# A change to a kernel

A Trainium2 kernel in Tile for eight cores. Each change is traced through the code before it is run; then its result is given, and at the end why.

## The inputs

From the reference program:

~~~python
kernel_name = 'mk_macaron_d1_jaxref_r8_7b21a2'
_drawn_inputs = setup_float32
def setup_float32(seed: int=0):
    np.random.seed(seed)
    _w = jnp.asarray
    def _L0_attn_setup():
        import jax, jax.numpy as jnp
        import numpy as np
        HIDDEN = 256
        N_HEADS = 16
        N_KV_HEADS = 4
        HEAD_DIM = 128
        THETA = 10000.0
        MASK_NEG = -2.3819763e+38
        def apply_rotary_emb(x, theta=THETA):
            B, S, H, D = x.shape
            half = D // 2
            freqs = 1.0 / theta ** (jnp.arange(0, D, 2, dtype=jnp.float32) / D)
            ang = jnp.arange(S, dtype=jnp.float32)[:, None] * freqs[None, :]
            cos = jnp.cos(ang)[None, :, None, :]
            sin = jnp.sin(ang)[None, :, None, :]
            xf = x.astype(jnp.float32)
            x1, x2 = (xf[..., :half], xf[..., half:])
            real = x1 * cos - x2 * sin
            imag = x1 * sin + x2 * cos
            return jnp.concatenate([real, imag], axis=-1).astype(x.dtype)
        key = jax.random.key(0)
        k1, k2, k3 = jax.random.split(key, 3)
        B, S = (2, 256)
        lim_qkv = 1.0 / np.sqrt(HIDDEN)
        lim_o = 1.0 / np.sqrt(N_HEADS * HEAD_DIM)
        x = jax.random.normal(k1, (B, S, HIDDEN), dtype=jnp.float32)
        Wqkv = jax.random.uniform(k2, (HIDDEN, (N_HEADS + 2 * N_KV_HEADS) * HEAD_DIM), minval=-lim_qkv, maxval=lim_qkv, dtype=jnp.float32)
        Wo = jax.random.uniform(k3, (N_HEADS * HEAD_DIM, HIDDEN), minval=-lim_o, maxval=lim_o, dtype=jnp.float32)
        return {'x': x, 'Wqkv': Wqkv, 'Wo': Wo}
    _L0_attn_in = _L0_attn_setup()
    def _L0_ffn_setup():
        import jax, jax.numpy as jnp
        import numpy as np
        B, T, D, F, E, K = (2, 128, 256, 96, 16, 2)
        key = jax.random.key(0)
        k0, k1, k2, k3, k4 = jax.random.split(key, 5)
        scale = 0.02
        return {'x': jax.random.normal(k0, (B, T, D), dtype=jnp.float32), 'router_w': jax.random.normal(k1, (D, E), dtype=jnp.float32) * scale, 'gate_w': jax.random.normal(k2, (E, D, F), dtype=jnp.float32) * scale, 'up_w': jax.random.normal(k3, (E, D, F), dtype=jnp.float32) * scale, 'down_w': jax.random.normal(k4, (E, F, D), dtype=jnp.float32) * scale}
    _L0_ffn_in = _L0_ffn_setup()
    _d = {'L0_attn_x': _L0_attn_in['x'], 'L0_attn_Wqkv': _L0_attn_in['Wqkv'], 'L0_attn_Wo': _L0_attn_in['Wo'], 'L0_ffn_router_w': _L0_ffn_in['router_w'], 'L0_ffn_gate_w': _L0_ffn_in['gate_w'], 'L0_ffn_up_w': _L0_ffn_in['up_w'], 'L0_ffn_down_w': _L0_ffn_in['down_w']}
    _x0 = _d['L0_attn_x']
    _d['L0_attn_x'] = jax.random.normal(jax.random.fold_in(jax.random.key(0), 1), (4, 512, 256), dtype=_x0.dtype)
    del _x0
    return _d
def setup_float32(seed=0):
    import zlib
    import numpy as np
    out = dict(_drawn_inputs(seed))
    spreads = {}
    factors = {'L0_ffn_router_w': 8.0,
     'L0_ffn_gate_w': 7.789,
     'L0_ffn_up_w': 7.719,
     'L0_ffn_down_w': 7.69}
    for name, (base, spread) in spreads.items():
        noise = np.random.default_rng([zlib.crc32(name.encode()), seed]).standard_normal(out[name].shape)
        drawn = base * np.exp(spread * noise) if base else spread * noise
        out[name] = jnp.asarray(drawn.astype(out[name].dtype))
    for name, factor in factors.items():
        out[name] = (out[name] * factor).astype(out[name].dtype)
    return out
def setup_inputs():
    return {k: jnp.asarray(v).astype(jnp.bfloat16) for k, v in setup_float32(0).items()}
~~~

## The kernel

This version passes the check below.

~~~python
import numpy as np
import ml_dtypes
from concourse import mybir, bass
from concourse.libnrt import PhysicalAddress
import concourse.replica_groups as rg
dt = mybir.dt
A = mybir.ActivationFunctionType
OP = mybir.AluOpType
F32, F16, BF = dt.float32, dt.float16, dt.bfloat16
PSUM = bass.MemoryType.PSUM
ENG = mybir.EngineType
def input_shard_spec():
    return {"L0_attn_x": (("core_a", "core_b"), None, None)}
def _tables():
    half = 64
    fr = 1.0 / 10000.0 ** (np.arange(0, 128, 2, dtype=np.float64) / 128)
    cs = np.zeros((2, 128, 2, 256), np.float32)
    bias = np.zeros((2, 128, 2), np.float32)
    for h in range(2):
        pos = np.concatenate([h * 128 + np.arange(128), (3 - h) * 128 + np.arange(128)])
        ang = (pos[None, :].astype(np.float32) * fr[:, None].astype(np.float32)).astype(np.float64)
        c, s = np.cos(ang), np.sin(ang)
        cs[h, :half, 0] = c
        cs[h, half:, 0] = c
        cs[h, :half, 1] = -s
        cs[h, half:, 1] = s
        bias[h, :, 0] = 0.0 if h == 1 else -1e30
        bias[h, :, 1] = 0.0 if h == 0 else -1e30
    sel = np.zeros((32, 4, 128), np.float32)
    for j in range(4):
        for p in range(128):
            e = 4 * j + p // 32
            sel[e, j, p] = 0.25
            sel[16 + e, j, p] = 0.25
    perm = np.zeros((128, 128), np.float32)
    for d in range(128):
        perm[(d + 64) % 128, d] = 1.0
    return (cs.astype(ml_dtypes.bfloat16), bias, sel.astype(np.float16), np.eye(128, dtype=np.float16),
            perm.astype(ml_dtypes.bfloat16))
def kernel(tc, ins, outs):
    nc = tc.nc
    x = ins["L0_attn_x"]
    wqkv_d, wo_d = ins["L0_attn_Wqkv"], ins["L0_attn_Wo"]
    rw_d, gw_d, uw_d, dw_d = (ins["L0_ffn_" + n] for n in ("router_w", "gate_w", "up_w", "down_w"))
    out = outs[0]
    cs_n, bias_n, sel_n, id_n, perm_n = _tables()
    cs_d = nc.inline_tensor(cs_n, name="rope_cs")
    bias_d = nc.inline_tensor(bias_n, name="part_bias")
    sel_d = nc.inline_tensor(sel_n, name="sel_tab")
    perm_d = nc.inline_tensor(perm_n, name="perm_tab")
    id_d = nc.inline_tensor(id_n, name="ident_tab")
    from contextlib import ExitStack
    with ExitStack() as es:
        cst = es.enter_context(tc.tile_pool(name="cst", bufs=1))
        sm = es.enter_context(tc.tile_pool(name="sm", bufs=4))
        wk = es.enter_context(tc.tile_pool(name="wk", bufs=3))
        ps = es.enter_context(tc.tile_pool(name="ps", bufs=6, space=PSUM))
        pa = es.enter_context(tc.tile_pool(name="pa", bufs=1, space=PSUM))
        gw = cst.tile([128, 2, 1536], BF, name="gw")
        uw = cst.tile([128, 2, 1536], BF, name="uw")
        def load_gu(eng, w, wd, j, k):
            eng.dma_start(out=w[:, k, j * 384:(j + 1) * 384].rearrange("d (e f) -> d e f", e=4),
                          in_=wd[4 * j:4 * j + 4, k * 128:(k + 1) * 128, :].rearrange("e d f -> d e f"))
        pid = nc.sync.partition_id()
        hh = pid % 2
        xb = cst.tile([128, 2, 256], BF, name="xb")
        nc.sync.dma_start(out=xb[:, 0, :], in_=x[0, bass.ds(hh * 128, 128), :])
        nc.sync.dma_start(out=xb[:, 1, :], in_=x[0, bass.ds((3 - hh) * 128, 128), :])
        ident = cst.tile([128, 128], F16, name="ident")
        nc.scalar.dma_start(out=ident[:], in_=id_d[:])
        load_gu(nc.scalar, gw, gw_d, 0, 0)
        load_gu(nc.scalar, gw, gw_d, 0, 1)
        load_gu(nc.scalar, uw, uw_d, 0, 0)
        load_gu(nc.scalar, uw, uw_d, 0, 1)
        rw = cst.tile([128, 2, 16], BF, name="rw")
        nc.sync.dma_start(out=rw[:], in_=rw_d.rearrange("(k p) e -> p k e", p=128))
        sel = cst.tile([32, 4, 128], F16, name="sel")
        nc.sync.dma_start(out=sel[:], in_=sel_d[:])
        for j in range(1, 4):
            for (w, wd) in ((gw, gw_d), (uw, uw_d)):
                for k in range(2):
                    load_gu(nc.sync, w, wd, j, k)
        dw = cst.tile([128, 12, 256], BF, name="dw")
        nc.sync.dma_start(out=dw[:].rearrange("p (j c) d -> p j c d", c=3),
                          in_=dw_d.rearrange("e f d -> (e f) d").rearrange("(j p c) d -> p j c d", j=4, c=3))
        wqkv = cst.tile([128, 2, 3072], BF, name="wqkv")
        wsrc = wqkv_d.rearrange("(k p) f -> p k f", p=128)
        nc.sync.dma_start(out=wqkv[:, :, 2048:3072], in_=wsrc[:, :, 2048:3072])
        cs = cst.tile([128, 2, 256], BF, name="cs")
        nc.sync.dma_start(out=cs[:], in_=cs_d[bass.ds(hh, 1)].rearrange("o p a t -> (o p) a t"))
        pb = cst.tile([128, 2], F32, name="pb")
        nc.sync.dma_start(out=pb[:], in_=bias_d[bass.ds(hh, 1)].rearrange("o p a -> (o p) a"))
        perm = cst.tile([128, 128], BF, name="perm")
        nc.sync.dma_start(out=perm[:], in_=perm_d[:])
        nc.sync.dma_start(out=wqkv[:, :, 0:2048], in_=wsrc[:, :, 0:2048])
        wo = cst.tile([128, 16, 256], BF, name="wo")
        nc.sync.dma_start(out=wo[:], in_=wo_d.rearrange("(h p) d -> p h d", p=128))
        nhalf = cst.tile([128, 1], F32, name="nhalf")
        nc.gpsimd.memset(nhalf[:], -0.5)
        dmy = cst.tile([128, 1], F32, name="dmy")
        nc.scalar.activation(dmy[:], nhalf[:], A.Silu)
        gat = [cst.tile([128, 8, 256], BF, name="gat%d" % t) for t in range(2)]
        for t in range(2):
            nc.gpsimd.memset(gat[t][:], 0.0)
        kv = cst.tile([128, 2056], BF, name="kv")
        kvp = cst.tile([128, 2056], BF, name="kvp")
        kT = kv[:, 0:1024].rearrange("p (g t) -> p g t", g=4)
        vA = kv[:, 1024:2056].rearrange("p (t g d) -> p t g d", t=2, g=4)
        kTp = kvp[:, 0:1024].rearrange("p (g t) -> p g t", g=4)
        vAp = kvp[:, 1024:2056].rearrange("p (t g d) -> p t g d", t=2, g=4)
        for t in range(2):
            nc.vector.memset(vA[:, t, :, 128:129], 1.0)
        def mm(tag="mm", shape=(128, 512), d=F32, name="mm"):
            return ps.tile(list(shape), d, name=name, tag="mm")
        def tsl(t):
            return slice(t * 128, (t + 1) * 128)
        def ln(xin):
            st = sm.tile([128, 6], F32, name="st")
            nc.vector.bn_stats(st[:], xin)
            mv = sm.tile([128, 2], F32, name="mv")
            nc.vector.bn_aggr(mv[:], st[:])
            ve = sm.tile([128, 1], F32, name="ve")
            nc.vector.tensor_scalar(ve[:], mv[:, 1:2], 1e-5, None, OP.add)
            rs = sm.tile([128, 1], F32, name="rs")
            nc.gpsimd.tensor_tensor(rs[:], ve[:], nhalf[:], op=OP.pow)
            hi = wk.tile([128, 256], F16, name="hi")
            nc.vector.tensor_scalar(hi[:], xin, mv[:, 0:1], rs[:], OP.subtract, OP.mult)
            return mv, rs, hi
        def tpose(src, xT, t, cp):
            tp = mm(shape=(128, 2, 128), d=F16, name="tp")
            for k in range(2):
                nc.tensor.transpose(tp[:, k], src[:, k * 128:(k + 1) * 128], ident[:])
            cp(xT[:, :, tsl(t)], tp[:])
        class Moe:
            def __init__(self, nm):
                self.xT = cst.tile([128, 2, 256], F16, name="xT" + nm)
                self.lT = cst.tile([128, 2, 256], F16, name="lT" + nm)
                self.cT = cst.tile([32, 256], F16, name="cT" + nm)
                self.cb = cst.tile([128, 4, 256], F32, name="cb" + nm)
                self.hs = [cst.tile([128, 2, 256], F16, name="h%d%s" % (p, nm)) for p in range(6)]
                self.gu = {}
                self.su = {}
                self.l = {}
            def ln_hi(self, xin, t):
                self.l[t] = (xin,) + ln(xin)
            def t_hi(self, t):
                tpose(self.l[t][3], self.xT, t, nc.vector.tensor_copy)
            def lo(self, t):
                xin, mv, rs, hi = self.l[t]
                xn = wk.tile([128, 256], F32, name="xn")
                nc.vector.tensor_scalar(xn[:], xin, mv[:, 0:1], rs[:], OP.subtract, OP.mult)
                lo = wk.tile([128, 256], F16, name="lo")
                nc.vector.tensor_tensor(lo[:], xn[:], hi[:], op=OP.subtract)
                tpose(lo, self.lT, t, nc.scalar.copy)
            def router(self, t):
                lg = mm(shape=(128, 16), name="lg")
                i = 0
                for src in (self.xT, self.lT):
                    for k in range(2):
                        nc.tensor.matmul(lg[:], src[:, k, tsl(t)], rw[:, k], start=i == 0, stop=i == 3)
                        i += 1
                m8 = sm.tile([128, 8], F32, name="m8")
                nc.vector.max(m8[:], lg[:])
                nm_ = sm.tile([128, 1], F32, name="nmid")
                nc.vector.tensor_scalar(nm_[:], m8[:, 0:1], m8[:, 1:2], -0.5, OP.add, OP.mult)
                th = sm.tile([128, 16], F32, name="th")
                nc.scalar.activation(th[:], lg[:], A.Tanh, bias=nm_[:])
                mk = sm.tile([128, 16], F32, name="mk")
                nc.vector.tensor_scalar(mk[:], lg[:], m8[:, 1:2], None, OP.is_ge)
                c = sm.tile([128, 16], F32, name="c")
                nc.vector.scalar_tensor_tensor(c[:], th[:], 1.0, mk[:], OP.add, OP.mult)
                ch = sm.tile([128, 32], F16, name="ch")
                nc.vector.tensor_copy(ch[:, 0:16], c[:])
                nc.vector.tensor_tensor(ch[:, 16:32], c[:], ch[:, 0:16], op=OP.subtract)
                self.l[t] = ch
            def ctr(self, t):
                ct = mm(shape=(32, 128), d=F16, name="ct")
                nc.tensor.transpose(ct[:], self.l[t][:], ident[:])
                nc.vector.tensor_copy(self.cT[:, tsl(t)], ct[:])
            def cbm(self):
                for jj in range(2):
                    cp = mm(shape=(128, 2, 256), name="cp")
                    for i in range(2):
                        nc.tensor.matmul(cp[:, i], sel[:, 2 * jj + i], self.cT[:], start=True, stop=True)
                    nc.scalar.copy(self.cb[:, 2 * jj:2 * jj + 2], cp[:])
            def gum(self, p, cols=slice(0, 256)):
                if p not in self.gu:
                    self.gu[p] = (mm(shape=(128, 2, 256), name="gp"), mm(shape=(128, 2, 256), name="up"))
                gp, up = self.gu[p]
                for (acc, w) in ((gp, gw), (up, uw)):
                    for i in range(2):
                        j, c = divmod(2 * p + i, 3)
                        for k in range(2):
                            nc.tensor.matmul(acc[:, i, cols], w[:, k, j * 384 + c:j * 384 + c + 382:3],
                                             self.xT[:, k, cols], start=k == 0, stop=k == 1)
            def act(self, p):
                gp, up = self.gu[p]
                s = wk.tile([128, 2, 256], F32, name="s")
                nc.scalar.activation(s[:], gp[:], A.Silu)
                su = wk.tile([128, 2, 256], F32, name="su", bufs=6)
                nc.vector.tensor_tensor(su[:], s[:], up[:], op=OP.mult)
                self.su[p] = su
            def hm(self, p):
                j0, j1 = (2 * p) // 3, (2 * p + 1) // 3
                cb = self.cb[:, j0:j0 + 1].broadcast_to([128, 2, 256]) if j0 == j1 else self.cb[:, j0:j0 + 2]
                eng = nc.gpsimd if p in (0, 2, 3) else nc.vector
                eng.tensor_tensor(self.hs[p][:], self.su[p][:], cb, op=OP.mult)
            def down(self, y, t, prange, first, last):
                for p in prange:
                    for i in range(2):
                        nc.tensor.matmul(y[:], self.hs[p][:, i, tsl(t)], dw[:, 2 * p + i],
                                         start=(p == first and i == 0), stop=(p == last and i == 1))
        y0s = [None, None]
        def ytile(t):
            return pa.tile([128, 256], F32, name="y%d" % t)
        es.enter_context(tc.manual_schedule(engines={ENG.PE}))
        x1 = cst.tile([128, 2, 256], F32, name="x1")
        aT = cst.tile([128, 2, 256], F16, name="aT")
        m = Moe("a")
        for t in range(2):
            m.ln_hi(xb[:, t], t)
        for t in range(2):
            m.t_hi(t)
        def moe_rest(m, fin):
            m.gum(2); m.act(2)
            for t in range(2):
                m.ctr(t)
            m.gum(3); m.act(3)
            m.cbm()
            for p in range(4):
                m.hm(p)
            m.gum(4); m.act(4); m.hm(4)
            m.gum(5); m.act(5); m.hm(5)
            y0, y1 = ytile(0), ytile(1)
            m.down(y0, 0, range(0, 5), 0, 5)
            m.down(y1, 1, range(0, 4), 0, 5)
            m.down(y0, 0, [5], 0, 5)
            fin(0, y0)
            m.down(y1, 1, [4, 5], 0, 5)
            fin(1, y1)
        m.gum(0); m.act(0)
        for t in range(2):
            m.lo(t)
        m.gum(1); m.act(1)
        for t in range(2):
            m.router(t)
        lns = {}
        def fin1(t, y):
            nc.vector.tensor_tensor(x1[:, t], y[:], xb[:, t], op=OP.add)
            lns[t] = ln(x1[:, t])
        moe_rest(m, fin1)
        nc.scalar.activation(dmy[:], dmy[:], A.Exp)
        groups = [list(range(8))]
        def target(base, r):
            return PhysicalAddress.from_phys(rg.logical_to_physical_core_id(base + r))
        kraw = cst.tile([128, 4, 256], BF, name="kraw")
        for t in range(2):
            tpose(lns[t][2], aT, t, nc.vector.tensor_copy)
            kp = mm(shape=(128, 4, 128), name="kp")
            for g in range(4):
                for k in range(2):
                    c0 = 2048 + g * 128
                    nc.tensor.matmul(kp[:, g], wqkv[:, k, c0:c0 + 128], aT[:, k, tsl(t)], start=k == 0, stop=k == 1)
            nc.scalar.copy(kraw[:, :, tsl(t)], kp[:])
            vp = mm(shape=(128, 4, 128), name="vp")
            for k in range(2):
                nc.tensor.matmul(vp[:], aT[:, k, tsl(t)], wqkv[:, k, 2560:3072], start=k == 0, stop=k == 1)
            nc.scalar.copy(vA[:, t, :, 0:128], vp[:])
            rp = mm(shape=(128, 4, 128), name="rp")
            nc.tensor.matmul(rp[:], perm[:], kraw[:, :, tsl(t)], start=True, stop=True)
            kc = wk.tile([128, 4, 128], BF, name="kc")
            ks = wk.tile([128, 4, 128], BF, name="ks")
            nc.vector.tensor_tensor(kc[:], kraw[:, :, tsl(t)], cs[:, 0:1, tsl(t)].broadcast_to([128, 4, 128]), op=OP.mult)
            nc.vector.tensor_tensor(ks[:], rp[:], cs[:, 1:2, tsl(t)].broadcast_to([128, 4, 128]), op=OP.mult)
            nc.vector.tensor_tensor(kT[:, :, tsl(t)], kc[:], ks[:], op=OP.add)
        qTs = [cst.tile([128, 4, 256], BF, name="qT%d" % g) for g in range(4)]
        def qproj(g):
            raw = wk.tile([128, 4, 256], BF, name="raw", bufs=4)
            rot = wk.tile([128, 4, 256], BF, name="rot", bufs=4)
            for a in range(0, 4, 2):
                qp = mm(shape=(128, 2, 256), name="qp")
                for i in range(2):
                    for k in range(2):
                        c0 = g * 512 + (a + i) * 128
                        nc.tensor.matmul(qp[:, i], wqkv[:, k, c0:c0 + 128], aT[:, k], start=k == 0, stop=k == 1)
                nc.scalar.copy(raw[:, a:a + 2], qp[:])
            nc.sync.dma_start(out=rot[0:64], in_=raw[64:128])
            nc.sync.dma_start(out=rot[64:128], in_=raw[0:64])
            qc = wk.tile([128, 4, 256], BF, name="qc")
            qs = wk.tile([128, 4, 256], BF, name="qs")
            nc.vector.tensor_tensor(qc[:], raw[:], cs[:, 0:1].broadcast_to([128, 4, 256]), op=OP.mult)
            nc.vector.tensor_tensor(qs[:], rot[:], cs[:, 1:2].broadcast_to([128, 4, 256]), op=OP.mult)
            nc.vector.tensor_tensor(qTs[g][:], qc[:], qs[:], op=OP.add)
        for g in range(4):
            qproj(g)
        atT = cst.tile([128, 16, 256], BF, name="atT")
        ob = cst.tile([128, 2, 256], BF, name="ob")
        SC = 128.0 ** -0.5
        with tc.collective(replica_groups=groups, shared_outs=[kvp[:], gat[0][:], gat[1][:]], sems=3) as cc:
            for arm in tc.SwitchCoreId([ENG.Pool], n=128):
                me = arm.logical % 8
                d = target(arm.logical - me, me ^ 1)
                cc.remote_dma(out_ap=kvp[:], in_ap=kv[:], pid=d.pnc, routing_id=d.rid,
                              dma_engine_mask=rg.get_dma_mask_from_physical(arm.pa.phys, d.phys),
                              remote_sem=cc.sems[0])
            cc.wait_inc(cc.sems[0], 16, acquire=[kvp[:]])
            BL = [(kT, vA, 0, 0, True, None), (kT, vA, 0, 1, False, None), (kT, vA, 1, 1, True, None),
                  (kTp, vAp, 0, 0, False, 0), (kTp, vAp, 0, 1, False, None), (kTp, vAp, 1, 1, False, 1)]
            pts, ans = {}, {}
            def S(g, n):
                kk, vv, bi, t, diag, bcol = BL[n]
                sp = mm(shape=(128, 4, 128), name="sp")
                nc.tensor.matmul(sp[:], kk[:, g, tsl(bi)], qTs[g][:, :, tsl(t)], start=True, stop=True)
                pt = wk.tile([128, 4, 128], BF, name="pt", bufs=14)
                if bcol is None:
                    nc.scalar.activation(pt[:], sp[:], A.Exp, scale=SC)
                else:
                    nc.scalar.activation(pt[:], sp[:], A.Exp, scale=SC, bias=pb[:, bcol:bcol + 1])
                if diag:
                    nc.gpsimd.affine_select(out=pt[:], in_=pt[:], pattern=[[0, 4], [1, 128]],
                                            compare_op=OP.is_ge, fill=0.0, base=0, channel_multiplier=-1)
                pts[g, n] = pt
            def AV(g, t, jp):
                if jp == 0:
                    ans[g, t] = wk.tile([128, 4, 128], F16, name="an", bufs=4)
                an = ans[g, t]
                ns = [n for n in range(6) if BL[n][3] == t]
                op = mm(shape=(128, 2, 129), name="op")
                for j in range(2):
                    for i, n in enumerate(ns):
                        nc.tensor.matmul(op[:, j], pts[g, n][:, 2 * jp + j], BL[n][1][:, BL[n][2], g],
                                         start=i == 0, stop=i == len(ns) - 1)
                rl = sm.tile([128, 2, 1], F32, name="rl")
                nc.vector.reciprocal(rl[:], op[:, :, 128:129])
                nc.vector.tensor_tensor(an[:, 2 * jp:2 * jp + 2], op[:, :, 0:128],
                                        rl[:].broadcast_to([128, 2, 128]), op=OP.mult)
            def T(g, t):
                tp = mm(shape=(128, 4, 128), d=F16, name="tp2")
                for j in range(4):
                    nc.tensor.transpose(tp[:, j], ans[g, t][:, j], ident[:])
                (nc.vector.tensor_copy if t == 0 else nc.scalar.copy)(atT[:, 4 * g:4 * g + 4, tsl(t)], tp[:])
            yo = {}
            def O(t, hs):
                if t not in yo:
                    yo[t] = ytile(t)
                for h in hs:
                    nc.tensor.matmul(yo[t][:], atT[:, h, tsl(t)], wo[:, h], start=h == 0, stop=h == 15)
            for g in range(4):
                fill = [] if g == 0 else [lambda g=g: AV(g - 1, 0, 0), lambda g=g: AV(g - 1, 0, 1),
                                          lambda g=g: AV(g - 1, 1, 0), lambda g=g: T(g - 1, 0),
                                          lambda g=g: AV(g - 1, 1, 1)]
                for n in range(6):
                    S(g, n)
                    if n == 0 and g >= 2:
                        T(g - 2, 1)
                    if n < len(fill):
                        fill[n]()
            T(2, 1)
            AV(3, 0, 0)
            AV(3, 0, 1)
            O(0, range(0, 5))
            AV(3, 1, 0)
            AV(3, 1, 1)
            T(3, 0)
            O(0, range(5, 12))
            T(3, 1)
            O(0, range(12, 16))
            nc.scalar.activation(dmy[:], dmy[:], A.Silu)
            x2 = cst.tile([128, 2, 256], F32, name="x2")
            m = Moe("b")
            nc.vector.tensor_tensor(x2[:, 0], yo[0][:], x1[:, 0], op=OP.add)
            m.ln_hi(x2[:, 0], 0)
            O(1, range(0, 16))
            nc.vector.tensor_tensor(x2[:, 1], yo[1][:], x1[:, 1], op=OP.add)
            m.ln_hi(x2[:, 1], 1)
            m.t_hi(0)
            m.gum(0, tsl(0))
            m.gum(1, tsl(0))
            m.t_hi(1)
            m.gum(0, tsl(1)); m.act(0)
            for t in range(2):
                m.lo(t)
            m.gum(1, tsl(1)); m.act(1)
            for t in range(2):
                m.router(t)
            def fin2(t, y):
                nc.vector.tensor_tensor(ob[:, t], y[:], x2[:, t], op=OP.add)
                nc.vector.tensor_copy(gat[t][:, t], ob[:, t])
                for arm in tc.SwitchCoreId([ENG.Pool], n=128):
                    me = arm.logical % 8
                    base = arm.logical - me
                    if me == 0:
                        tot = 0
                        for r in range(1, 8):
                            mk = rg.get_dma_mask_from_physical(target(base, r).phys, arm.pa.phys)
                            tot += bin(mk).count("1")
                        cc.wait_inc(cc.sems[1 + t], tot, acquire=[gat[t][:]])
                    else:
                        d = target(base, 0)
                        mk = rg.get_dma_mask_from_physical(arm.pa.phys, d.phys)
                        b, h = me // 2, me % 2
                        cc.remote_dma(out_ap=gat[t][:, 2 * b + (h if t == 0 else 1 - h)], in_ap=ob[:, t],
                                      pid=d.pnc, routing_id=d.rid, dma_engine_mask=mk, remote_sem=cc.sems[1 + t])
                for i in range(2):
                    eng = nc.sync if i == 0 else nc.scalar
                    eng.dma_start(out=out.rearrange("b (k p) d -> p k b d", p=128)[:, 2 * t + i],
                                  in_=gat[t][:, i::2])
            moe_rest(m, fin2)
~~~

## The check

Each version is built for the chip and then run in the instruction-level simulator with its race detector on. The run must end, and the outputs must be finite and agree with the reference within bounds. A version can fail by a data race, a semaphore race, a deadlock, NaN or inf, wrong values, a read of memory that it has not written, or a refusal by the build. The simulator fills memory that was never written with NaN and refuses most reads of bytes that still belong to an earlier tile. Tile gives a tile its slot at its first write; tiles of one tag take their slots in the order in which the code first writes them, while other ready work may be reordered; a deadlock over slots is found when the kernel is built. The race detector takes semaphore waits and drains, with what follows from them, as order. Queue order serves between TensorE's matmuls and transposes, except in the row-tile case below; on another engine it does not order a compute instruction's write after an earlier compute instruction's read, whatever the distance. It also counts as data races, when nothing orders them, two engines on one PSUM bank and 32-partition quadrant, reads included; two matmuls from different row tiles of one tiling mode into one bank and quadrant; and two Pool instructions in which different Q7 cores both read or both write the same 16 partitions, the cores being counted from each operand's start partition. A wait on an engine's compute instruction covers its earlier compute instructions. Most reads of SBUF or PSUM bytes last written under another tensor's name are refused, padding included.

## Change 1, to the kernel above

~~~diff
--- before.py
+++ after.py
@@ -54,24 +54,23 @@
         cst = es.enter_context(tc.tile_pool(name="cst", bufs=1))
         sm = es.enter_context(tc.tile_pool(name="sm", bufs=4))
         wk = es.enter_context(tc.tile_pool(name="wk", bufs=3))
-        ps = es.enter_context(tc.tile_pool(name="ps", bufs=6, space=PSUM))
-        pa = es.enter_context(tc.tile_pool(name="pa", bufs=1, space=PSUM))
+        ps = es.enter_context(tc.tile_pool(name="ps", bufs=8, space=PSUM))
         gw = cst.tile([128, 2, 1536], BF, name="gw")
         uw = cst.tile([128, 2, 1536], BF, name="uw")
         def load_gu(eng, w, wd, j, k):
             eng.dma_start(out=w[:, k, j * 384:(j + 1) * 384].rearrange("d (e f) -> d e f", e=4),
                           in_=wd[4 * j:4 * j + 4, k * 128:(k + 1) * 128, :].rearrange("e d f -> d e f"))
-        pid = nc.sync.partition_id()
-        hh = pid % 2
-        xb = cst.tile([128, 2, 256], BF, name="xb")
-        nc.sync.dma_start(out=xb[:, 0, :], in_=x[0, bass.ds(hh * 128, 128), :])
-        nc.sync.dma_start(out=xb[:, 1, :], in_=x[0, bass.ds((3 - hh) * 128, 128), :])
         ident = cst.tile([128, 128], F16, name="ident")
         nc.scalar.dma_start(out=ident[:], in_=id_d[:])
         load_gu(nc.scalar, gw, gw_d, 0, 0)
-        load_gu(nc.scalar, gw, gw_d, 0, 1)
-        load_gu(nc.scalar, uw, uw_d, 0, 0)
-        load_gu(nc.scalar, uw, uw_d, 0, 1)
+        xb = cst.tile([128, 2, 256], BF, name="xb")
+        hh = nc.sync.partition_id() % 2
+        ha = nc.scalar.partition_id() % 2
+        nc.sync.dma_start(out=xb[:, 0, :], in_=x[0, bass.ds(hh * 128, 128), :])
+        nc.scalar.dma_start(out=xb[:, 1, :], in_=x[0, bass.ds((3 - ha) * 128, 128), :])
+        load_gu(nc.sync, gw, gw_d, 0, 1)
+        load_gu(nc.sync, uw, uw_d, 0, 0)
+        load_gu(nc.sync, uw, uw_d, 0, 1)
         rw = cst.tile([128, 2, 16], BF, name="rw")
         nc.sync.dma_start(out=rw[:], in_=rw_d.rearrange("(k p) e -> p k e", p=128))
         sel = cst.tile([32, 4, 128], F16, name="sel")
@@ -95,13 +94,11 @@
         nc.sync.dma_start(out=wqkv[:, :, 0:2048], in_=wsrc[:, :, 0:2048])
         wo = cst.tile([128, 16, 256], BF, name="wo")
         nc.sync.dma_start(out=wo[:], in_=wo_d.rearrange("(h p) d -> p h d", p=128))
-        nhalf = cst.tile([128, 1], F32, name="nhalf")
+        nhalf = cst.tile([128, 2], F32, name="nhalf")
         nc.gpsimd.memset(nhalf[:], -0.5)
         dmy = cst.tile([128, 1], F32, name="dmy")
-        nc.scalar.activation(dmy[:], nhalf[:], A.Silu)
+        nc.scalar.activation(dmy[:], nhalf[:, 0:1], A.Silu)
         gat = [cst.tile([128, 8, 256], BF, name="gat%d" % t) for t in range(2)]
-        for t in range(2):
-            nc.gpsimd.memset(gat[t][:], 0.0)
         kv = cst.tile([128, 2056], BF, name="kv")
         kvp = cst.tile([128, 2056], BF, name="kvp")
         kT = kv[:, 0:1024].rearrange("p (g t) -> p g t", g=4)
@@ -114,18 +111,23 @@
             return ps.tile(list(shape), d, name=name, tag="mm")
         def tsl(t):
             return slice(t * 128, (t + 1) * 128)
-        def ln(xin):
-            st = sm.tile([128, 6], F32, name="st")
-            nc.vector.bn_stats(st[:], xin)
-            mv = sm.tile([128, 2], F32, name="mv")
-            nc.vector.bn_aggr(mv[:], st[:])
-            ve = sm.tile([128, 1], F32, name="ve")
-            nc.vector.tensor_scalar(ve[:], mv[:, 1:2], 1e-5, None, OP.add)
-            rs = sm.tile([128, 1], F32, name="rs")
-            nc.gpsimd.tensor_tensor(rs[:], ve[:], nhalf[:], op=OP.pow)
+        def ln_a(xins):
+            n = len(xins)
+            mv = sm.tile([128, n, 2], F32, name="mv%d" % n)
+            for i, xin in enumerate(xins):
+                st = sm.tile([128, 6], F32, name="st")
+                nc.vector.bn_stats(st[:], xin)
+                nc.vector.bn_aggr(mv[:, i], st[:])
+            ve = sm.tile([128, n, 1], F32, name="ve%d" % n)
+            nc.vector.tensor_scalar(ve[:], mv[:, :, 1:2], 1e-5, None, OP.add)
+            rs = sm.tile([128, n, 1], F32, name="rs%d" % n)
+            nc.gpsimd.tensor_tensor(rs[:], ve[:], nhalf[:, 0:n].rearrange("p (n o) -> p n o", o=1), op=OP.pow)
+            return [(xin, mv[:, i, 0:1], rs[:, i]) for i, xin in enumerate(xins)]
+        def ln_b(l):
+            xin, mu, rs = l
             hi = wk.tile([128, 256], F16, name="hi")
-            nc.vector.tensor_scalar(hi[:], xin, mv[:, 0:1], rs[:], OP.subtract, OP.mult)
-            return mv, rs, hi
+            nc.vector.tensor_scalar(hi[:], xin, mu, rs, OP.subtract, OP.mult)
+            return l + (hi,)
         def tpose(src, xT, t, cp):
             tp = mm(shape=(128, 2, 128), d=F16, name="tp")
             for k in range(2):
@@ -141,42 +143,50 @@
                 self.gu = {}
                 self.su = {}
                 self.l = {}
-            def ln_hi(self, xin, t):
-                self.l[t] = (xin,) + ln(xin)
             def t_hi(self, t):
                 tpose(self.l[t][3], self.xT, t, nc.vector.tensor_copy)
             def lo(self, t):
-                xin, mv, rs, hi = self.l[t]
+                xin, mu, rs, hi = self.l[t]
                 xn = wk.tile([128, 256], F32, name="xn")
-                nc.vector.tensor_scalar(xn[:], xin, mv[:, 0:1], rs[:], OP.subtract, OP.mult)
+                nc.vector.tensor_scalar(xn[:], xin, mu, rs, OP.subtract, OP.mult)
                 lo = wk.tile([128, 256], F16, name="lo")
                 nc.vector.tensor_tensor(lo[:], xn[:], hi[:], op=OP.subtract)
-                tpose(lo, self.lT, t, nc.scalar.copy)
-            def router(self, t):
-                lg = mm(shape=(128, 16), name="lg")
-                i = 0
-                for src in (self.xT, self.lT):
-                    for k in range(2):
-                        nc.tensor.matmul(lg[:], src[:, k, tsl(t)], rw[:, k], start=i == 0, stop=i == 3)
-                        i += 1
-                m8 = sm.tile([128, 8], F32, name="m8")
-                nc.vector.max(m8[:], lg[:])
-                nm_ = sm.tile([128, 1], F32, name="nmid")
-                nc.vector.tensor_scalar(nm_[:], m8[:, 0:1], m8[:, 1:2], -0.5, OP.add, OP.mult)
-                th = sm.tile([128, 16], F32, name="th")
-                nc.scalar.activation(th[:], lg[:], A.Tanh, bias=nm_[:])
-                mk = sm.tile([128, 16], F32, name="mk")
-                nc.vector.tensor_scalar(mk[:], lg[:], m8[:, 1:2], None, OP.is_ge)
-                c = sm.tile([128, 16], F32, name="c")
+                self.lo_ = getattr(self, "lo_", {})
+                self.lo_[t] = lo
+            def t_lo(self, t):
+                tpose(self.lo_[t], self.lT, t, nc.scalar.copy)
+            def router(self, tl):
+                n = len(tl)
+                lg = mm(shape=(128, n, 16), name="lg")
+                for q, t in enumerate(tl):
+                    i = 0
+                    for src in (self.xT, self.lT):
+                        for k in range(2):
+                            nc.tensor.matmul(lg[:, q], src[:, k, tsl(t)], rw[:, k], start=i == 0, stop=i == 3)
+                            i += 1
+                m8 = sm.tile([128, n, 8], F32, name="m8_%d" % n)
+                for q in range(n):
+                    nc.vector.max(m8[:, q], lg[:, q])
+                ss = sm.tile([128, n, 1], F32, name="ss%d" % n)
+                nc.vector.tensor_tensor(ss[:], m8[:, :, 0:1], m8[:, :, 1:2], op=OP.add)
+                z = sm.tile([128, n, 16], F32, name="z%d" % n)
+                nc.vector.scalar_tensor_tensor(z[:], lg[:], 2.0, ss[:].broadcast_to([128, n, 16]), OP.mult, OP.subtract)
+                th = sm.tile([128, n, 16], F32, name="th%d" % n)
+                nc.scalar.activation(th[:], z[:], A.Tanh, scale=0.5)
+                mk = sm.tile([128, n, 16], F32, name="mk%d" % n)
+                nc.vector.tensor_tensor(mk[:], lg[:], m8[:, :, 1:2].broadcast_to([128, n, 16]), op=OP.is_ge)
+                c = sm.tile([128, n, 16], F32, name="c%d" % n)
                 nc.vector.scalar_tensor_tensor(c[:], th[:], 1.0, mk[:], OP.add, OP.mult)
-                ch = sm.tile([128, 32], F16, name="ch")
-                nc.vector.tensor_copy(ch[:, 0:16], c[:])
-                nc.vector.tensor_tensor(ch[:, 16:32], c[:], ch[:, 0:16], op=OP.subtract)
-                self.l[t] = ch
-            def ctr(self, t):
-                ct = mm(shape=(32, 128), d=F16, name="ct")
-                nc.tensor.transpose(ct[:], self.l[t][:], ident[:])
-                nc.vector.tensor_copy(self.cT[:, tsl(t)], ct[:])
+                ch = sm.tile([128, n, 32], F16, name="ch%d" % n)
+                nc.vector.tensor_copy(ch[:, :, 0:16], c[:])
+                nc.vector.tensor_tensor(ch[:, :, 16:32], c[:], ch[:, :, 0:16], op=OP.subtract)
+                for q, t in enumerate(tl):
+                    self.l[t] = ch[:, q]
+            def ctr(self):
+                ct = mm(shape=(32, 2, 128), d=F16, name="ct")
+                for t in range(2):
+                    nc.tensor.transpose(ct[:, t], self.l[t], ident[:])
+                nc.vector.tensor_copy(self.cT[:], ct[:].rearrange("p t q -> p (t q)"))
             def cbm(self):
                 for jj in range(2):
                     cp = mm(shape=(128, 2, 256), name="cp")
@@ -212,50 +222,57 @@
                                          start=(p == first and i == 0), stop=(p == last and i == 1))
         y0s = [None, None]
         def ytile(t):
-            return pa.tile([128, 256], F32, name="y%d" % t)
-        es.enter_context(tc.manual_schedule(engines={ENG.PE}))
+            return mm(shape=(128, 256), name="y%d" % t)
+        es.enter_context(tc.manual_schedule(engines={ENG.PE, ENG.DVE, ENG.Activation}))
         x1 = cst.tile([128, 2, 256], F32, name="x1")
         aT = cst.tile([128, 2, 256], F16, name="aT")
         m = Moe("a")
-        for t in range(2):
-            m.ln_hi(xb[:, t], t)
+        ls = ln_a([xb[:, 0], xb[:, 1]])
+        for t in range(2):
+            m.l[t] = ln_b(ls[t])
         for t in range(2):
             m.t_hi(t)
-        def moe_rest(m, fin):
-            m.gum(2); m.act(2)
-            for t in range(2):
-                m.ctr(t)
+        for t in range(2):
+            m.lo(t)
+        def moe_tail(m, fin):
             m.gum(3); m.act(3)
+            m.ctr()
+            m.gum(4); m.act(4)
             m.cbm()
-            for p in range(4):
+            m.gum(5)
+            for p in (0, 1, 2):
                 m.hm(p)
-            m.gum(4); m.act(4); m.hm(4)
-            m.gum(5); m.act(5); m.hm(5)
+            m.act(5)
+            for p in (3, 4, 5):
+                m.hm(p)
             y0, y1 = ytile(0), ytile(1)
             m.down(y0, 0, range(0, 5), 0, 5)
-            m.down(y1, 1, range(0, 4), 0, 5)
+            m.down(y1, 1, range(0, 3), 0, 5)
             m.down(y0, 0, [5], 0, 5)
             fin(0, y0)
-            m.down(y1, 1, [4, 5], 0, 5)
+            m.down(y1, 1, [3, 4, 5], 0, 5)
             fin(1, y1)
         m.gum(0); m.act(0)
         for t in range(2):
-            m.lo(t)
-        m.gum(1); m.act(1)
-        for t in range(2):
-            m.router(t)
+            m.t_lo(t)
+        m.gum(1)
+        m.router([0, 1])
+        m.act(1)
+        m.gum(2); m.act(2)
         lns = {}
         def fin1(t, y):
             nc.vector.tensor_tensor(x1[:, t], y[:], xb[:, t], op=OP.add)
-            lns[t] = ln(x1[:, t])
-        moe_rest(m, fin1)
-        nc.scalar.activation(dmy[:], dmy[:], A.Exp)
+            lns[t] = ln_b(ln_a([x1[:, t]])[0])
+        for t in range(2):
+            nc.gpsimd.memset(gat[t][:], 0.0)
+        moe_tail(m, fin1)
+        nc.scalar.activation(dmy[:], m.su[5][:, 0, 0:1], A.Exp, scale=0.0)
         groups = [list(range(8))]
         def target(base, r):
             return PhysicalAddress.from_phys(rg.logical_to_physical_core_id(base + r))
         kraw = cst.tile([128, 4, 256], BF, name="kraw")
         for t in range(2):
-            tpose(lns[t][2], aT, t, nc.vector.tensor_copy)
+            tpose(lns[t][3], aT, t, nc.vector.tensor_copy)
             kp = mm(shape=(128, 4, 128), name="kp")
             for g in range(4):
                 for k in range(2):
@@ -287,12 +304,15 @@
             nc.sync.dma_start(out=rot[0:64], in_=raw[64:128])
             nc.sync.dma_start(out=rot[64:128], in_=raw[0:64])
             qc = wk.tile([128, 4, 256], BF, name="qc")
+            nc.vector.tensor_tensor(qc[:], raw[:], cs[:, 0:1].broadcast_to([128, 4, 256]), op=OP.mult)
+            return qc, rot
+        def qfin(g, qc, rot):
             qs = wk.tile([128, 4, 256], BF, name="qs")
-            nc.vector.tensor_tensor(qc[:], raw[:], cs[:, 0:1].broadcast_to([128, 4, 256]), op=OP.mult)
             nc.vector.tensor_tensor(qs[:], rot[:], cs[:, 1:2].broadcast_to([128, 4, 256]), op=OP.mult)
             nc.vector.tensor_tensor(qTs[g][:], qc[:], qs[:], op=OP.add)
-        for g in range(4):
-            qproj(g)
+        qq = [qproj(g) for g in range(4)]
+        qfin(0, *qq[0])
+        qfin(1, *qq[1])
         atT = cst.tile([128, 16, 256], BF, name="atT")
         ob = cst.tile([128, 2, 256], BF, name="ob")
         SC = 128.0 ** -0.5
@@ -351,6 +371,8 @@
                                           lambda g=g: AV(g - 1, 1, 1)]
                 for n in range(6):
                     S(g, n)
+                    if n == 5 and g < 2:
+                        qfin(g + 2, *qq[g + 2])
                     if n == 0 and g >= 2:
                         T(g - 2, 1)
                     if n < len(fill):
@@ -365,24 +387,28 @@
             O(0, range(5, 12))
             T(3, 1)
             O(0, range(12, 16))
-            nc.scalar.activation(dmy[:], dmy[:], A.Silu)
+            nc.scalar.activation(dmy[:], pts[3, 5][:, 0, 0:1], A.Silu, scale=0.0)
             x2 = cst.tile([128, 2, 256], F32, name="x2")
             m = Moe("b")
             nc.vector.tensor_tensor(x2[:, 0], yo[0][:], x1[:, 0], op=OP.add)
-            m.ln_hi(x2[:, 0], 0)
+            m.l[0] = ln_b(ln_a([x2[:, 0]])[0])
             O(1, range(0, 16))
+            m.t_hi(0)
+            m.lo(0)
+            m.gum(0, tsl(0))
             nc.vector.tensor_tensor(x2[:, 1], yo[1][:], x1[:, 1], op=OP.add)
-            m.ln_hi(x2[:, 1], 1)
-            m.t_hi(0)
-            m.gum(0, tsl(0))
+            m.l[1] = ln_b(ln_a([x2[:, 1]])[0])
+            m.t_lo(0)
             m.gum(1, tsl(0))
             m.t_hi(1)
+            m.router([0])
             m.gum(0, tsl(1)); m.act(0)
-            for t in range(2):
-                m.lo(t)
+            m.lo(1)
             m.gum(1, tsl(1)); m.act(1)
-            for t in range(2):
-                m.router(t)
+            m.t_lo(1)
+            m.gum(2)
+            m.router([1])
+            m.act(2)
             def fin2(t, y):
                 nc.vector.tensor_tensor(ob[:, t], y[:], x2[:, t], op=OP.add)
                 nc.vector.tensor_copy(gat[t][:, t], ob[:, t])
@@ -405,4 +431,4 @@
                     eng = nc.sync if i == 0 else nc.scalar
                     eng.dma_start(out=out.rearrange("b (k p) d -> p k b d", p=128)[:, 2 * t + i],
                                   in_=gat[t][:, i::2])
-            moe_rest(m, fin2)
+            moe_tail(m, fin2)
~~~

### Trace

**Step 1. The hunks in order.**
- Pools: `pa` (bufs=1, two PSUM names) goes; `ps` grows from 6 to 8 slots, all under tag "mm".
- Loads: `xb` half 1 is now loaded from the scalar queue with its own `ha`; three `load_gu` calls move to sync.
- `nhalf` becomes [128,2]; the `gat` memsets move down to before the first `moe_tail`.
- `ln` splits into `ln_a` (n inputs together, names `mv1`/`mv2` etc.) and `ln_b` (writes `hi`).
- `Moe`: `lo` splits into `lo` and `t_lo`; `router` takes a list; `ctr` does both transposes into one tile.
- `ytile` draws from tag "mm"; `manual_schedule` now covers PE, DVE and Activation.
- `moe_rest` becomes `moe_tail` with a new order; the dummy activations read `su[5]` and `pts[3, 5]`.
- `qproj` splits: it writes `raw`, `rot`, `qc` and returns; `qfin` writes `qs` and `qTs[g]`. All four `qproj` calls come first; `qfin(2)` and `qfin(3)` go into the S loop.
- Phase b is reordered around `O(1, ...)`.

**Step 2. PSUM space.** Before there were 6 slots plus `y0` and `y1`, one bank each: 8. Now there are 8 slots of at most 2 KiB (`sp` is 4·128·4 = 2048 bytes). The Trainium skill's PSUM page gives 8 banks per partition, so the space fits exactly.

**Step 3. Loads.** Is `ha` valid on the scalar queue? It comes from `nc.scalar.partition_id() % 2`, so the register belongs to the engine that issues the DMA. `(3 - ha) * 128` gives 384 or 256, within 512 rows. The `load_gu` destinations `[:, k, j*384:(j+1)*384]` are unchanged, and each (w, j, k) is still loaded once: j=0 has gw k0 on scalar, the other three on sync. Complete.

**Step 4. `ln_a` and `ln_b`.** For n=2: `mv` is [128,2,2] and `bn_aggr` writes `mv[:, i]`, which is [128,2]. `ve` is [128,2,1], and `nhalf[:, 0:n]` rearranged is [128,2,1], matching `rs`. `rs[:, i]` and `mv[:, i, 0:1]` are [128,1] fp32 scalars in SBUF. Both `nhalf` columns are written by `nc.gpsimd.memset(nhalf[:], -0.5)`. With bufs=4, `mv1` is taken four times (twice in `fin1`, twice in phase b) and `mv2` once. No shape or slot trouble appears here.

**Step 5. Router arithmetic.** The old form was tanh(lg − 0.5(m0+m1)). The new `z` = 2·lg − (m0+m1), then `A.Tanh, scale=0.5` gives the same value. `mk` is `lg >= m8[1]`, as before. Each of `z` and `mk` has only `lg` in PSUM, so the rule of one PSUM tensor input holds. Two groups share the `lg` bank: q=0 finishes its four matmuls before q=1 starts with `start`, which clears bits and not data. The values stand.

**Step 6. `ctr`.** `ct` is (32, 2, 128) F16, and `self.l[t]` is `ch[:, q]`, [128,32]. Each transpose yields 32×128 at `ct[:, t]`, unit step and even length. The copy fills all 256 columns of `cT`. In phase b `lo(0)` reads `self.l[0]` before `router([0])` replaces it, and `lo(1)` reads before `router([1])`. Correct.

**Step 7. Slots of "mm" in phase b.** Could the merged tag cycle? Number them: yo0=0, op 1, op 2, tp2 3, tp2 4, yo1=5, tp 6, gp0=7, up0=8, then `t_lo(0)` 9, gp1=10, up1=11, `t_hi(1)` 12, lg 13, `t_lo(1)` 14, gp2=15, up2=16, lg 17. In code order `m.gum(0, tsl(1)); m.act(0)` frees tiles 7 and 8 before `m.gum(2)` writes 15 and 16, and `act(1)` frees 10 before gp3=18. The reader of yo1=5, the `x2[:, 1]` add, precedes `router([0])`, which writes tile 13. In `moe_tail`, `gum(5)` comes before `act(5)`, with gp5/up5 live beside finished cp tiles. In code order every earlier tile has its last reader before the ninth one needs its slot, so program order on PE, DVE and ACT is satisfiable.

**Step 8. Dummy activations and `gat`.** `m.su[5][:, 0, 0:1]` is [128,1], written by `act(5)`; the next `su` tile comes only in phase b. `pts[3, 5]` is the last `pt` written, so nothing takes its slot. The `gat` memsets still precede the collective, which names both in `shared_outs`. Both read written bytes.

**Step 9. `qproj` and `qfin`: slots of `raw`, `rot`, `qc`.** The pool is `wk = ... tile_pool(name="wk", bufs=3)`. `raw` and `rot` carry `bufs=4`, enough for four groups open at once. `qc` does not: `qc = wk.tile([128, 4, 256], BF, name="qc")` takes the pool's 3.

Does any group's `qc` get released before the fourth is written? The code runs `qq = [qproj(g) for g in range(4)]`. By hand:
- g=0: DVE writes `qc` into slot 0.
- g=1: DVE writes `qc` into slot 1.
- g=2: DVE writes `qc` into slot 2.
- g=3: the `nc.vector.tensor_tensor(qc[:], raw[:], ...)` is the first write of a fourth tile and needs a slot released.

The only reader of `qc` 0 is `nc.vector.tensor_tensor(qTs[g][:], qc[:], qs[:], op=OP.add)` in `qfin(0, *qq[0])`, written after the whole list. The readers of `qc` 1, 2 and 3 come later still, 2 and 3 inside the S loop.

Before the change each `qproj` finished its own add, so at most one was necessarily open.

**Step 10. Can the DVE take `qfin(0)` first?** Both instructions are on `nc.vector`. The changed line is `tc.manual_schedule(engines={ENG.PE, ENG.DVE, ENG.Activation})`, entered before this code and held by the ExitStack to the end. With DVE in the set, its instructions keep the written order. So `qc` 3's write stands ahead of `qfin(0)`'s add on DVE, while it needs the slot that this add would free. The cycle is: write of `qc` 3 → release of `qc` 0 → add of `qfin(0)` → (DVE order) write of `qc` 3. No other engine reads or releases `qc`. The cycle has no dependence on timing or core, and slot allocation meets it at build.

**Step 11. Remaining places.** `qs` is created and consumed within each `qfin`, so 3 slots serve. `qTs[2]` is finished after `S(0, 5)` and first read at `S(2, 0)`; `qTs[3]` is finished in g=1 and read in g=3. `hi` and `lo` have at most two open with 3 slots. `hm` for p=0, 2, 3 stays on Pool, with `hs[p]` a separate tile each. `down(y1, ..., range(0, 3))` then `[3, 4, 5]` covers 0 to 5 once, with start at p=0 and stop at p=5.

**Step 12. Weighing.** One fault was found: four `qc` tiles open with three slots, on an engine whose order is now fixed. It is certain on every schedule that keeps DVE order and is met while the kernel is built, before any value or race can appear. The residue of doubt is whether manual scheduling of DVE really forbids lifting `qfin(0)` ahead; the printed name and its use say it does. The forecast is a slot deadlock.

Verdict before the run: it deadlocks (chance of passing: 5 in 100).

### Result

The version deadlocked.

~~~text
concourse.bass_interp.DeadlockException: Deadlock detected!
Tile qc_516 (needed by I-517, InstTensorTensor from kernel.py::307) is waiting for a slot of tag 'qc' (without tag= or offset=, a tile's tag is its name) of pool 'wk' (bufs=3); all of that tag's slots are held by qc_462, qc_480, qc_498.
If the tiles on a line above must be live at the same time, raise bufs= for their tag or give some of them another tag.
Core 0, ins I-519, InstTensorTensor from kernel.py::311 deadlocked waiting for instruction I-517, InstTensorTensor from kernel.py::307 to start in instruction I-519
Core 0, ins I-520, InstTensorTensor from kernel.py::312 deadlocked waiting for instruction I-519, InstTensorTensor from kernel.py::311 to complete in instruction I-520
Core 0, ins I-522, InstTensorTensor from kernel.py::311 deadlocked waiting for instruction I-520, InstTensorTensor from kernel.py::312 to start in instruction I-522
Core 0, ins I-522, InstTensorTensor from kernel.py::311 deadlocked waiting for instruction I-519, InstTensorTensor from kernel.py::311 to start in instruction I-522
Core 0, ins I-523, InstTensorTensor from kernel.py::312 deadlocked waiting for instruction I-522, InstTensorTensor from kernel.py::311 to complete in instruction I-523
Core 0, ins I-660, InstMatmult from kernel.py::333 deadlocked waiting for instruction I-520, InstTensorTensor from kernel.py::312 to complete in instruction I-660
Core 0, ins I-662, InstActivation from kernel.py::336 deadlocked waiting for instruction I-660, InstMatmult from kernel.py::333 to complete in instruction I-662
Core 0, ins I-663, InstTensorScalarAffineSelect from kernel.py::340 deadlocked waiting for instruction I-662, InstActivation from kernel.py::336 to complete in instruction I-663
Core 0, ins I-665, InstMatmult from kernel.py::333 deadlocked waiting for instruction I-520, InstTensorTensor from kernel.py::312 to complete in instruction I-665
Core 0, ins I-665, InstMatmult from kernel.py::333 dea
~~~

## Trying a fix

Steps 9 and 10 found this: qc_516 is the fourth `qc`, I-517 its write; qc_462, qc_480 and qc_498 hold all three slots, and I-519 and I-520 are `qfin(0)`. The message is cut. A fourth slot keeps the split; `raw` and `rot` already have four.

~~~diff
--- before.py
+++ after.py
@@ -304,5 +304,5 @@
             nc.sync.dma_start(out=rot[0:64], in_=raw[64:128])
             nc.sync.dma_start(out=rot[64:128], in_=raw[0:64])
-            qc = wk.tile([128, 4, 256], BF, name="qc")
+            qc = wk.tile([128, 4, 256], BF, name="qc", bufs=4)
             nc.vector.tensor_tensor(qc[:], raw[:], cs[:, 0:1].broadcast_to([128, 4, 256]), op=OP.mult)
             return qc, rot
~~~

Four slots hold the four open `qc` tiles, so the fourth write no longer needs a later add. The slot costs 2048 bytes per partition; `cst` and `wk` then total about 189,000 bytes, under the roughly 208 KiB usable. In every other tag, including "mm" with eight slots, the needed release comes earlier in code order. What remains is a race or value fault in the reordered code that the build failure hid; none is visible. Chance of passing: 87 in 100.

The patched version passed the check.

The run confirms that the fourth `qc` slot was all the check lacked; the patched version was not run on a chip. The patch cures the fault and keeps every part of the change. It gives up 2048 bytes of SBUF per partition and no overlap. Calling `qfin(0, *qq[0])` before the fourth `qproj` would also free a slot in time, but would undo part of the split.

## Why change 1 failed

The deciding rule, from the message, is that a tag's tiles share its `bufs` slots, and that the engine keeps its written order here ("waiting for instruction I-517 ... to start").

In the kernel before the change each `qproj` ended with its own add, so in code order group 0's `qc` was read before group 1's was written, and DVE was not in `manual_schedule`. There three slots sufficed.

On a chip. The build stops while the instructions are being ordered, so no program exists and nothing reaches a chip.

The trace in hindsight. Steps 9 and 10 decided it, and they hold: the slot count, and the only reader placed after the list on an engine with fixed order. That the add frees the first slot is read from the code.

Step 12's doubt, whether listing DVE keeps `qfin(0)` from moving ahead, rested on the name `manual_schedule`; the line in which I-519, the `qs` product of `qfin(0)`, waits for I-517 to start settles it, since that product reads nothing that I-517 writes.

Step 7's slot count for "mm" and Step 11's slot counts named no second fault, and the patched version passed with only `qc` altered.

To carry over. When a loop body is split so that all first halves run before the second halves on an engine with a fixed order, count, for each tile handed across the split, how many are open at once against its own `bufs`.
